# A change to a kernel

A Trainium2 kernel in raw Bass. Each change is traced through the code before it is run; then its result is given, and at the end why.

## The inputs

From the reference program:

~~~python
kernel_name = 'mk_gnn_resnorm_d2_gnn_r8_33d477'
~~~

The reference program's inputs, by name, type and shape:

~~~text
x: float32 [384, 1024]
src: int32 [6528]
dst: int32 [6528]
edge_type_5: int32 [6528]
edge_type_8: int32 [6528]
L0_gnn_edge_type_weights: float32 [4]
L0_gnn_wq: float32 [1024, 1024]
L0_gnn_bq: float32 [1024]
L0_gnn_wk: float32 [1024, 1024]
L0_gnn_bk: float32 [1024]
L0_gnn_wv: float32 [1024, 1024]
L0_gnn_bv: float32 [1024]
L0_gnn_wiq: float32 [1024, 1024]
L0_gnn_biq: float32 [1024]
L0_gnn_wik: float32 [1024, 1024]
L0_gnn_bik: float32 [1024]
L0_gnn_wiv: float32 [1024, 1024]
L0_gnn_biv: float32 [1024]
L0_gnn_wo: float32 [1024, 1024]
L0_gnn_bo: float32 [1024]
L1_gnn_weight: float32 [8, 1024, 1024]
L1_gnn_root: float32 [1024, 1024]
L1_gnn_bias: float32 [1024]
L1_gnn_w_gate: float32 [2048, 1024]
L1_gnn_b_gate: float32 [1024]
~~~

## The kernel

This version passes the check below. Parts that the changes do not touch are left out, as marked.

~~~python
import concourse.bass as bass
from concourse import mybir
from contextlib import ExitStack
F32 = mybir.dt.float32
F32R = mybir.dt.float32r
BF16 = mybir.dt.bfloat16
F16 = mybir.dt.float16
I32 = mybir.dt.int32
ALU = mybir.AluOpType
ACT = mybir.ActivationFunctionType
AX = mybir.AxisListType
P = 128
N = 384
NT = N // P
D = 1024
KT = D // P
H = 16
DH = D // H
E = 6528
EC = E // P
R = 8
EPS = 1e-5
HALF = 512
UNIT = KT * P
RING = 4
U_F1 = 0
U_F2 = 3 * KT
U_V2 = 5 * KT
U_WO = 6 * KT
U_ROOT = 7 * KT
U_REL = 8 * KT
U_GX = U_REL + R * KT
U_GU = U_GX + KT
# ... lines 34 to 44 stand in the diff
PLACES = R * PAIRS
ABSENT = -1e30
# ... lines 47 to 55 stand in the diff
        base = nc.sbuf_base
        base = (base + 31) // 32 * 32
        place = [base]
        def region(size):
            at = place[0]
            place[0] += (size + 31) // 32 * 32
            return at
        def sb(name, cols, dt, at=None, parts=P):
            size = cols * (2 if dt in (BF16, F16) else 4)
            if at is None:
                at = region(size)
            return nc.alloc_sbuf_tensor_at(name, [parts, cols], dt, offset=at)
        raw = sb("raw", RING * UNIT, F32)
        w_hi = sb("w_hi", RING * UNIT, F32R)
        w_lo = sb("w_lo", RING * UNIT, F32R)
        ACTS = KT * N
        z1 = region(2 * 3 * ACTS * 4)
        z1b = z1 + 3 * ACTS * 4
        z2 = region(4 * ACTS * 4 + 6 * P * 4)
        z3 = region(2 * ACTS * 4)
        t1_hi = sb("t1_hi", 3 * ACTS, F32R, z1)
        t1_lo = sb("t1_lo", 3 * ACTS, F32R, z1b)
        early = z1b + 2 * ACTS * 4
        erow_i = sb("erow_i", 4 * P, I32, early, EC)
        erow_h = sb("erow_h", P, I32, early + 4 * P * 4, EC)
        erow_a = sb("erow_a", P, F32, early + 5 * P * 4, EC)
        erow_k = sb("erow_k", 2 * P, I32, early + 6 * P * 4, EC)
        erow_f = sb("erow_f", 3 * P, F32, early + 8 * P * 4, EC)
        no_diag = sb("no_diag", P, F32, early + 11 * P * 4)
        nothing = sb("nothing", PAIRS, F32, z1 + 2 * ACTS * 4)
# ... lines 86 to 95 stand in the diff
        a_lo = sb("a_lo", R * NT * N, F32R, z1)
        x1h_hi = sb("x1h_hi", ACTS, F32R, z1b)
        x1h_lo = sb("x1h_lo", ACTS, F32R, z1b + ACTS * 4)
        rcount = sb("rcount", R * N, F32, z1b + 2 * ACTS * 4)
        u_nat = sb("u_nat", ACTS, F32, z1)
        gated = sb("gated", ACTS, F32, z1 + ACTS * 4)
        fixed = sb("fixed", ACTS, F32, z1 + 2 * ACTS * 4)
        KEY = ACTS // P
        key2 = [sb("key2_a", KEY * P, F32, z2), sb("key2_b", KEY * P, F32, z2 + 2 * ACTS * 4),
                sb("key2_c", (EC - 2 * KEY) * P, F32, z2 + 4 * ACTS * 4 + 3 * P * 4)]
        key3 = [sb("key3_a", KEY * P, F32, z2 + ACTS * 4), sb("key3_b", (EC - KEY) * P, F32, z2 + 3 * ACTS * 4)]
# ... lines 107 to 115 left out
        xt_hi = sb("xt_hi", ACTS, F32R, z3)
        xt_lo = sb("xt_lo", ACTS, F32R, z3 + ACTS * 4)
        v2_hi = sb("v2_hi", ACTS, F32R, z3)
        v2_lo = sb("v2_lo", ACTS, F32R, z3 + ACTS * 4)
        x1t_hi = sb("x1t_hi", ACTS, F32R, z3)
        x1t_lo = sb("x1t_lo", ACTS, F32R, z3 + ACTS * 4)
# ... lines 122 to 127 stand in the diff
        ones = sb("ones", P, F32)
        ones_r = sb("ones_r", P, F32R)
        later = sb("later", P, F32)
        same = sb("same", P, F32)
        cols = sb("cols", 3 * EC, F32)
        C_PAIR, C_PLACE, C_KIND = (i * EC for i in range(3))
# ... lines 134 to 138 left out
        place_at = sb("place_at", 2 * EC, I32)
        mask_value = sb("mask_value", EC, F32)
        kind_value = sb("kind_value", EC, F32)
        most = sb("most", 1, F32)
        counted = sb("counted", 1, I32)
        junk = sb("junk", P, F32)
        bias_col = sb("bias_col", 6 * KT, F32)
# ... lines 146 to 152 stand in the diff
        nhalf = sb("nhalf", NT, F32)
        vare = sb("vare", NT, F32)
        negmean = sb("negmean", NT, F32)
        shift = sb("shift", NT, F32)
        assert place[0] <= nc.sbuf_usable_end, (place[0], nc.sbuf_usable_end)
        bank = [ctx.enter_context(nc.psum_tensor(f"bank{i}", [P, HALF], F32)) for i in range(8)]
        def sem(name):
            return ctx.enter_context(nc.semaphore(name))
        raw_loaded = [sem(f"raw_loaded{j}") for j in range(RING)]
        hi_split = sem("hi_split")
        lo_split = sem("lo_split")
        unit_done = sem("unit_done")
        x_loaded = [sem(f"x_loaded{c}") for c in range(XC)]
        small_loaded = sem("small_loaded")
        rows_made = sem("rows_made")
        rows_stored = sem("rows_stored")
# ... lines 169 to 181 stand in the diff
        const_made = sem("const_made")
        warm_zeros = sem("warm_zeros")
        x_hi = sem("x_hi")
        x_ready = sem("x_ready")
        f_hi = sem("f_hi")
        f_lo = sem("f_lo")
# ... lines 188 to 190 left out
        tw_act = sem("tw_act")
        tw_dve = sem("tw_dve")
        v_summed = sem("v_summed")
        v_hi = sem("v_hi")
        v_ready = sem("v_ready")
        score_done = sem("score_done")
        logit_made = sem("logit_made")
        exp_done = sem("exp_done")
        rsum = sem("rsum")
        prob_ready = sem("prob_ready")
# ... lines 201 to 239 left out
        out_made = sem("out_made")
        stored = sem("stored")
        FIRST_LO = 2
# ... lines 243 to 248 stand in the diff
            return key2[c // KEY][:, c % KEY * P:(c % KEY + 1) * P]
        def key3_row(c):
            return key3[min(c // KEY, 1)][:, (c if c < KEY else c - KEY) * P:(c + 1 if c < KEY else c + 1 - KEY) * P]
        CNT_BANKS = 2
        def turned(t, half):
            return bank[2 * t + half][:, :].rearrange("p (k n) -> p k n", k=KT // 2)
# ... lines 255 to 269 stand in the diff
            p, j = divmod(n, 2 * NT)
            return p, 1 - j // NT, j % NT
        def prob_tile(g, e):
            return prob[2 * (g // NT % 2) + e][:, g % NT * N:(g % NT + 1) * N]
        block = ctx.enter_context(nc.Block())
        @block.sync
        def _(sp):
            for c in range(XC):
                s = slice(c * ACTS // XC, (c + 1) * ACTS // XC)
                sp.dma_start(xt_raw[:, s], x_t[:, s]).then_inc(x_loaded[c], 16)
                if c == 0:
                    sp.dma_start(raw[:, 0:UNIT], weights[0]).then_inc(raw_loaded[0], 16)
            for j in range(1, RING):
                sp.dma_start(raw[:, j * UNIT:(j + 1) * UNIT], weights[j]).then_inc(raw_loaded[j], 16)
            def load(u, j):
# ... lines 285 to 302 stand in the diff
            sp.dma_start(row_bias[:, :], bias.partition_broadcast(P)).then_inc(rb_loaded, 16)
            with sp.Fori(U_REL // RING, U_GU // RING) as i:
                for j in range(RING):
                    load(i * RING + j, j)
            sp.wait_ge(u_made, 2 * NT)
            sp.dma_start(row_bias[:, :], b_gate.partition_broadcast(P)).then_inc(bg_loaded, 16)
# ... lines 309 to 311 left out
            for n in range(2 * NT):
                sp.wait_ge(out_made, n + 1)
                sp.dma_start(out[n // 2][:, n % 2 * HALF:(n % 2 + 1) * HALF],
                             result[:, n * HALF:(n + 1) * HALF]).then_inc(stored, 16)
            sp.wait_ge(stored, 16 * 2 * NT)
        @block.gpsimd
        def _(pool):
            g = nc.gpsimd
            g.memset(ident[:, :], 0.0).then_inc(const_made, 1)
            g.memset(ones[:, :], 1.0).then_inc(const_made, 1)
            g.memset(nhalf[:, :], -0.5).then_inc(const_made, 1)
            g.iota(spare_i[:, 0:1], pattern=[[0, 1]], base=P * PAIRS, channel_multiplier=1).then_inc(const_made, 1)
            g.iota(spare_i[:, 1:2], pattern=[[0, 1]], base=P * PLACES, channel_multiplier=1).then_inc(const_made, 1)
            pool.wait_ge(const_made, 5)
            g.affine_select(out=ident[:, :], in_=ident[:, :], compare_op=ALU.not_equal, fill=1.0, base=0,
                            pattern=[[-1, P]], channel_multiplier=1).then_inc(const_made, 1)
            g.affine_select(out=later[:, :], in_=ones[:, :], compare_op=ALU.is_gt, fill=0.0, base=0,
                            pattern=[[1, P]], channel_multiplier=-1).then_inc(const_made, 1)
            g.memset(nothing[:, :], 0.0).then_inc(const_made, 1)
            g.memset(absent[:, :], ABSENT).then_inc(const_made, 1)
            def split_lo(u, j):
                pool.wait_ge(hi_split, u + 1)
# ... lines 334 to 339 stand in the diff
            for k in range(2):
                pool.dma_start(key_rows[k, :].rearrange("(c p) -> c p", p=P),
                               erow_f[:, k * P:(k + 1) * P]).then_inc(rows_stored, 16)
            pool.wait_ge(rows_stored, 2 * 16)
            for k, rows, landed in ((0, key2, key2_loaded), (1, key3, key3_loaded)):
                at = 0
                for row in rows:
                    pool.dma_start(row[:, :], key_rows[k, at:at + row.shape[1]].partition_broadcast(P)).then_inc(landed, 16)
                    at += row.shape[1]
# ... lines 349 to 368 stand in the diff
                    pool.wait_ge(count_sent, 16 * c)
# ... lines 370 to 393 stand in the diff
            for j in range(RING // 2):
                split_lo(U_ROOT + j, j)
            def inv_std(n):
# ... lines 397 to 401 left out
                g.tensor_tensor(shift[:, t:t + 1], negmean[:, t:t + 1], rstd[:, t:t + 1],
                                ALU.mult).then_inc(shift_made, 1)
# ... lines 404 to 415 left out
        def _(act):
# ... lines 417 to 421 left out
            def split_unit(u):
                if u < UNITS:
                    if u >= RING:
                        act.wait_ge(unit_done, u - RING + 1)
                    split_hi(u, u % RING, u // RING)
# ... lines 427 to 438 left out
            a.activation(tw2[:, :], tw2[:, :], ACT.Exp).then_inc(tw_act, 1)
            act.wait_ge(tw_dve, 2)
            a.activation(tw2[:, :], tw2[:, :], ACT.Ln).then_inc(tw_act, 1)
            def split_next(first_round, j, lead=0):
                act.wait_ge(raw_loaded[j % RING], (first_round + (j - lead) // RING + 2) * 16)
                s = slice(j % RING * UNIT, (j % RING + 1) * UNIT)
                a.activation(w_hi[:, s], raw[:, s], ACT.Copy).then_inc(hi_split, 1)
            def take_tile(u, j):
                act.wait_ge(unit_done, u + 1)
                a.activation(t1_hi[:, bass.ds(u * N, N)], bank[j % RING][:, 0:N], ACT.Identity,
                             bias=bias_col[:, bass.ds(u, 1)]).then_inc(f_hi, 1)
            act.wait_ge(small_loaded, 48)
            with act.Fori(0, 2) as i:
# ... lines 452 to 479 stand in the diff
                for e in range(2):
                    n = 2 * g + e
                    act.wait_ge(logit_made, n + 1)
                    a.activation(prob_tile(g, e), logit_slot(n), ACT.Exp, scale=-1.0, bias=low_at(n),
                                 accum_out=sum_at(n)).then_inc(exp_done, 1)
            def take_pt(u):
                for n in (2 * u, 2 * u + 1):
                    act.wait_ge(p_turned, n + 1)
                    if n >= 2 * NT:
                        act.wait_ge(pv_done, n - 2 * NT + 1)
                    a.activation(pt_slot(pt_hi, n), bank[4 + n % 3][:, 0:N], ACT.Copy).then_inc(pt_hi_made, 1)
            def take_o(p):
# ... lines 492 to 510 stand in the diff
                split_unit(u)
            def apply_norm(n, s, src, done):
                act.wait_ge(shift_made, n + 1)
# ... lines 514 to 516 left out
            def take_x1t(t):
                for half in range(2):
                    act.wait_ge(x1_turned, 2 * t + half + 1)
                    a.activation(x1t_tile(x1t_hi, t, half), turned(t, half), ACT.Copy).then_inc(x1t_hi_made, 1)
            def take_counts(n):
                act.wait_ge(cnt_summed, n + 1)
                r = n % R
                a.activation(rcount[:, r * N:(r + 1) * N], bank[6 + r % CNT_BANKS][:, 0:N],
                             ACT.Copy).then_inc(cnt_taken, 1)
# ... lines 526 to 578 left out
        def _(v):
            d = nc.vector
            chained = [0]
            def after(ins):
                chained[0] += 1
                ins.then_inc(dve, 1)
                v.wait_ge(dve, chained[0])
# ... lines 586 to 593 left out
            def next_lo(u):
                v.wait_ge(lo_split, u)
                v.wait_ge(hi_split, u + 1)
                s = slice(u % RING * UNIT, (u % RING + 1) * UNIT)
                d.tensor_tensor(w_lo[:, s], raw[:, s], w_hi[:, s], ALU.subtract).then_inc(lo_split, 1)
# ... lines 599 to 616 left out
            d.scalar_tensor_tensor(erow_f[:, P:2 * P], rel_row, float(PAIRS), erow_a[:, :],
                                   ALU.mult, ALU.add).then_inc(rows_made, 1)
# ... lines 619 to 622 left out
            d.tensor_tensor(tw2[:, :], tw[:, :], tw3[:, :], ALU.min).then_inc(tw_dve, 1)
            v.wait_ge(tw_act, 1)
            d.tensor_scalar(tw2[:, :], tw2[:, :], 1.0, None, ALU.add).then_inc(tw_dve, 1)
            v.wait_ge(tw_act, 2)
            v.wait_ge(tw_dve, 2)
            after(d.tensor_scalar(tw3[:, :], tw[:, :], 0.0, None, ALU.max))
# ... lines 629 to 634 stand in the diff
                                             no_diag[:, :], ALU.mult, ALU.add)
                if t < NT - 1:
                    after(ins)
                else:
                    ins.then_inc(absent_made, 1)
            after(d.tensor_scalar(same[:, :], later[:, :], LATER - 1.0, 1.0, ALU.mult, ALU.add))
            after(d.tensor_copy(spare[:, :], spare_i[:, :]))
            def take_tile(u):
# ... lines 643 to 645 left out
                else:
                    hi, lo = (t2[:, (u - U_F2) * N:(u - U_F2 + 1) * N] for t2 in (t2_hi, t2_lo))
                d.scalar_tensor_tensor(lo, bank[u % RING][:, 0:N], bias_col[:, u:u + 1], hi,
                                       ALU.add, ALU.subtract).then_inc(f_lo, 1)
            def find_same(row, key, n):
# ... lines 651 to 659 stand in the diff
                v.wait_ge(cols_turned, 3)
                after(d.tensor_copy(cols[:, :], bank[7][:, 0:3 * EC]))
                for k in range(2):
                    after(d.tensor_scalar(to_spare[:, k * EC:(k + 1) * EC], cols[:, k * EC:(k + 1) * EC], -1.0,
                                          spare[:, k:k + 1], ALU.mult, ALU.add))
                kind = cols[:, C_KIND:C_KIND + EC]
                after(d.tensor_scalar(mask_value[:, :], kind, 0.0, tw[:, 0:1], ALU.is_equal, ALU.mult))
                for n in range(1, 4):
                    after(d.tensor_scalar(kind_value[:, :], kind, float(n), tw[:, n:n + 1], ALU.is_equal, ALU.mult))
                    ins = d.tensor_tensor(mask_value[:, :], mask_value[:, :], kind_value[:, :], ALU.add)
                    if n < 3:
# ... lines 671 to 701 stand in the diff
                    n = 2 * g + e
# ... lines 703 to 709 stand in the diff
                v.wait_ge(exp_done, 2 * g + 2)
                d.reciprocal(inverse_at(2 * g, 2), sum_at(2 * g, 2)).then_inc(rsum, 1)
            def take_pt_lo(u):
                for n in (2 * u, 2 * u + 1):
                    v.wait_ge(pt_hi_made, n + 1)
                    d.tensor_tensor(pt_slot(pt_lo, n), bank[4 + n % 3][:, 0:N], pt_slot(pt_hi, n),
                                    ALU.subtract).then_inc(pt_ready, 1)
            def take_o_lo(p):
                v.wait_ge(o_hi_made, p + 1)
# ... lines 719 to 738 stand in the diff
            for t in range(NT):
                ins = d.tensor_tensor(x1[:, t * D:(t + 1) * D], x1[:, t * D:(t + 1) * D], row_bias[:, :],
                                      ALU.add)
                after(ins)
            d.tensor_copy(junk[:, 0:1], sm[:, 0:1]).then_inc(xb_made, 1)
# ... lines 744 to 746 left out
            def norm_stats(t):
                after(d.bn_aggr(mv[:, 2 * t:2 * t + 2], stats[:, 12 * t:12 * t + 12]))
                after(d.tensor_scalar(negmean[:, t:t + 1], mv[:, 2 * t:2 * t + 1], -1.0, None, ALU.mult))
                d.tensor_scalar(vare[:, t:t + 1], mv[:, 2 * t + 1:2 * t + 2], EPS, None,
                                ALU.add).then_inc(var_made, 1)
            def take_x1t_lo(t):
                for half in range(2):
                    v.wait_ge(x1t_hi_made, 2 * t + half + 1)
# ... lines 755 to 832 left out
        def _(pe):
            mm = nc.tensor.matmul
            def three(dst, l_hi, l_lo, r_hi, r_lo, start, stop):
                mm(dst, l_hi, r_hi, start=start, stop=False)
                mm(dst, l_hi, r_lo, start=False, stop=False)
                return mm(dst, l_lo, r_hi, start=False, stop=stop)
            def f_unit(u, j, src_hi, src_lo, at, piecewise=False):
                pe.wait_ge(lo_split, u + 1)
                for k in range(KT):
# ... lines 842 to 845 left out
                    last = three(bank[j % RING][:, 0:N], w_hi[:, w], w_lo[:, w], src_hi[:, m], src_lo[:, m],
# ... lines 847 to 854 left out
            for j in range(1, KT):
                pe.wait_ge(f_lo, j + 1)
                f_unit(j, j, xt_hi, xt_lo, 0)
                if j == 2:
                    pe.wait_ge(rows_made, 3)
                    pe.wait_ge(const_made, 6)
                    for n in range(3):
                        nc.tensor.transpose(bank[7][:, n * EC:(n + 1) * EC], erow_f[:, n * P:(n + 1) * P],
                                            ident[0:EC, 0:EC]).then_inc(cols_turned, 1)
            with pe.Fori(KT // RING, 3 * KT // RING) as i:
                for j in range(RING):
                    pe.wait_ge(f_lo, i * RING + (j + 1))
                    f_unit(i * RING + j, j, xt_hi, xt_lo, 0)
            pe.wait_ge(f_lo, U_F2 + RING - 2 * KT)
            for h in range(2):
                if h == 1:
                    pe.wait_ge(f_lo, U_F2 + RING - KT)
                with pe.Fori(0, KT // RING) as i:
                    for j in range(RING):
                        pe.wait_ge(f_lo, i * RING + (U_F2 + h * KT + j + 1))
# ... lines 875 to 898 stand in the diff
                        last = nc.tensor.transpose(bank[4 + n % 3][:, t * P:(t + 1) * P],
                                                   prob_tile(p * NT + t, e)[:, m * P:(m + 1) * P], ident[:, :])
                    last.then_inc(p_turned, 1)
# ... lines 902 to 918 stand in the diff
                pe.wait_ge(lo_split, u + 1)
                for t in range(NT):
                    if wait_tile:
# ... lines 922 to 961 stand in the diff
                    weigh_v(g - WEIGH)
            pe.wait_ge(pt_ready, 2 * PAIRED)
            for k in range(4):
                n_tile(k * UNIT, o_hi, o_lo, k * N, 2, k == 0, False).then_inc(unit_done, 1)
# ... lines 966 to 969 left out
            for t in range(NT):
                for k in range(KT - 2, KT):
                    if t == 0:
                        pe.wait_ge(lo_split, U_WO + k + 1)
                    last = n_tile(k % RING * UNIT, o_hi, o_lo, k * N, t, False, k == KT - 1)
                    if t == NT - 1 and k < KT - 1:
                        last.then_inc(unit_done, 1)
                last.then_inc(wo_summed if t < NT - 1 else unit_done, 1)
            def turn_x1(t):
                pe.wait_ge(x1_made, t + 1)
                for half in range(2):
                    for q in range(KT // 2):
                        k = half * (KT // 2) + q
                        last = nc.tensor.transpose(turned(t, half)[:, q, :], x1[:, t * D + k * P:t * D + (k + 1) * P],
                                                   ident[:, :])
                    last.then_inc(x1_turned, 1)
            def count(n, with_lo):
# ... lines 987 to 990 left out
                for t in range(NT):
                    m = slice((r * NT + t) * N, (r * NT + t + 1) * N)
                    last = mm(dst, ones_r[:, :], a_hi[:, m], start=t == 0, stop=t == NT - 1 and not with_lo)
                if with_lo:
                    for t in range(NT):
                        m = slice((r * NT + t) * N, (r * NT + t + 1) * N)
                        last = mm(dst, ones_r[:, :], a_lo[:, m], start=False, stop=t == NT - 1)
# ... lines 998 to 1003 left out
            for t in range(NT):
# ... lines 1005 to 1013 left out
                for k in range(2):
                    if t == 0:
                        pe.wait_ge(lo_split, U_ROOT + k + 1)
                    last = n_tile(k * UNIT, x1t_hi, x1t_lo, k * N, t, k == 0, False)
# ... lines 1018 to 1023 left out
            def sum_edges(k, at, with_lo):
                dst = bank[6 + k % 2][:, 0:N]
                for s_ in range(NT):
# ... lines 1027 to 1031 left out
                    last = mm(dst, x1h_lo[:, s], a_hi[:, m], start=False, stop=s_ == NT - 1)
                last.then_inc(agg_done, 1)
            def relations(with_lo):
# ... lines 1035 to 1037 left out
                def weigh_mean(n, k):
                    pe.wait_ge(mean_ready, n + 2)
                    pe.wait_ge(lo_split, n + (U_REL + 1))
                    for t in range(NT):
                        last = n_tile(k % RING * UNIT, mean_hi, mean_lo, k % 2 * N, t, False, False)
# ... lines 1043 to 1056 left out
                for t in range(NT):
                    for k in range(KT - 2, KT):
# ... lines 1059 to 1061 left out
                        last = n_tile(k % RING * UNIT, mean_hi, mean_lo, k % 2 * N, t, False, k == KT - 1)
# ... lines 1063 to 1077 left out
            for k in range(KT):
                n_unit(U_GX + k, x1t_hi, x1t_lo, k, k == 0, False,
                       (lambda t: pe.wait_ge(u_made, 2 * t + 2)) if k == 0 else None)
                for kk in range(2 * k, min(2 * k + 2, KT)):
                    if kk >= 2:
                        pe.wait_ge(ut_ready, kk - 1)
                    for t in range(NT):
                        last = nc.tensor.transpose(
# ... lines 1086 to 1091 left out
            for n in range(2 * NT):
                t, half = divmod(n, 2)
                for k in range(KT - RING, KT):
# ... lines 1095 to 1098 left out
                    last = three(bank[n][:, :], ut_hi[:, l], ut_lo[:, l], w_hi[:, w], w_lo[:, w],
# ... lines 1100 to 1137 left out
~~~

## The check

Each version is built for the chip and then run in the instruction-level simulator with its race detector on. The run must end, and the outputs must be finite and agree with the reference within bounds. A version can fail by a data race, a semaphore race, a deadlock, NaN or inf, wrong values, a read of memory that it has not written, or a refusal by the build. The simulator fills memory that was never written with NaN and refuses most reads of bytes that still belong to an earlier tile.

## Change 1, to the kernel above

~~~diff
--- before.py
+++ after.py
@@ -34,11 +34,12 @@
 UNITS = U_GU + KT
 XC = 4
 WARM_UP = 20
-GROUPS = (0, 10, 20, 30, 40, EC)
-PER_TILE = 5
-MASK_FROM = 5
-COUNT_FROM = 16
-COUNT_BEHIND = 18
+LATE = 26
+EARLY_GROUPS = ((0, 5), (5, 10), (10, 15), (15, 20), (20, LATE))
+LATE_GROUPS = ((26, 31), (31, 36), (36, 41), (41, 46), (46, EC))
+COUNT_GROUPS = EARLY_GROUPS + LATE_GROUPS
+FIND_FROM = 4
+ALONE = 10
 LATER = 256.0
 EXACT = 4096.0
 PAIRS = NT * N
@@ -47,9 +48,14 @@
 SCORE_SCALE = 1.0 / (DH ** 0.5)
 PAIRED = H // 2 * NT
 SLOTS = 8
+SUMS = 16
 TURN = 4
 WEIGH = 5
 TAKE = WEIGH + NT
+SCORE_BEHIND = (6, 8, 10, 12, 17, 19)
+NARROW = 4
+EARLY = len(SCORE_BEHIND)
+V_BANK = (0, 1, 4, 5, 6, 7)
 def build(nc, x_nat, x_t, edges, keys_src, keys_dst, type_w, bias_f, bo, bias, b_gate, weights, out):
     ctx = ExitStack()
     with ctx:
@@ -86,10 +92,9 @@
         absent = sb("absent", PAIRS, F32, z1 + 2 * ACTS * 4 + PAIRS * 4)
         logit_a = sb("logit_a", 2 * NT * N, F32, z1)
         logit_b = sb("logit_b", 2 * N, F32, z1b + 2 * NT * N * 4)
-        prob = [sb(f"prob{i}", NT * N, F32, at) for i, at in
-                enumerate((z1b, z1b + NT * N * 4, z1 + 6 * NT * N * 4, z1 + 7 * NT * N * 4))]
+        prob = [sb(f"prob{i}", NT * N, F32, at) for i, at in enumerate((z1b, z1b + NT * N * 4, z1 + 4 * NT * N * 4, z1 + 5 * NT * N * 4))]
         pt_hi = sb("pt_hi", 2 * NT * N, F32R, z1 + 2 * NT * N * 4)
-        pt_lo = sb("pt_lo", 2 * NT * N, F32R, z1 + 4 * NT * N * 4)
+        pt_lo = sb("pt_lo", 2 * NT * N, F32R, z1 + 6 * NT * N * 4)
         o_hi = sb("o_hi", ACTS, F32R, z1b + ACTS * 4)
         o_lo = sb("o_lo", ACTS, F32R, z1b + 2 * ACTS * 4)
         a_cnt = sb("a_cnt", R * NT * N, F32, z1)
@@ -122,6 +127,8 @@
         mask_at = region(NT * N * 4)
         mask = sb("mask", NT * N, F32, mask_at)
         row_bias = sb("row_bias", D, F32, mask_at)
+        mask_late = sb("mask_late", PAIRS, F32, z3)
+        mask_kept = sb("mask_kept", PAIRS, F32, z3 + PAIRS * 4)
         xt_raw = sb("xt_raw", ACTS, F32, z1)
         zeros = sb("zeros", N, BF16)
         ident = sb("ident", P, F32)
@@ -146,7 +153,7 @@
         tw = sb("tw", 4, F32)
         tw2 = sb("tw2", 4, F32)
         tw3 = sb("tw3", 4, F32)
-        sm = sb("sm", 3 * SLOTS, F32)
+        sm = sb("sm", SLOTS + 2 * SUMS, F32)
         stats = sb("stats", NT * 12, F32)
         mv = sb("mv", NT * 2, F32)
         rstd = sb("rstd", NT, F32)
@@ -169,13 +176,16 @@
         key2_loaded = sem("key2_loaded")
         key3_loaded = sem("key3_loaded")
         absent_made = sem("absent_made")
+        late_cleared = sem("late_cleared")
         mask_cleared = sem("mask_cleared")
         count_cleared = sem("count_cleared")
         same_found = sem("same_found")
         value_made = sem("value_made")
         mask_placed = sem("mask_placed")
+        late_placed = sem("late_placed")
         count_placed = sem("count_placed")
         mask_sent = sem("mask_sent")
+        late_sent = sem("late_sent")
         count_sent = sem("count_sent")
         mask_loaded = sem("mask_loaded")
         a_loaded = sem("a_loaded")
@@ -243,6 +253,8 @@
         key_rows = nc.dram_tensor("key_rows", (2, E), F32, kind="Internal").ap()
         mask_table = nc.dram_tensor("mask_table", (P * PAIRS + P, 1), F32, kind="Internal").ap()
         count_table = nc.dram_tensor("count_table", (P * PLACES + P, 1), F32, kind="Internal").ap()
+        late_table = nc.dram_tensor("late_table", (P * PAIRS + P, 1), F32, kind="Internal").ap()
+        late_image = late_table[0:P * PAIRS, :].rearrange("(p n) a -> p (n a)", p=P)
         mask_image = mask_table[0:P * PAIRS, :].rearrange("(p n) a -> p (n a)", p=P)
         count_image = count_table[0:P * PLACES, :].rearrange("(p n) a -> p (n a)", p=P)
         def key2_row(c):
@@ -255,15 +267,17 @@
         def x1t_tile(x1t, t, half):
             return x1t[:, half * (ACTS // 2):(half + 1) * (ACTS // 2)]\
                 .rearrange("p (k n) -> p k n", k=KT // 2)[:, :, t * P:(t + 1) * P]
+        def score_bank(g, e):
+            return bank[(2 if g < NARROW or g % 2 else 0) + e]
         def logit_slot(n):
             n %= SLOTS
             return logit_a[:, n * N:(n + 1) * N] if n < 2 * NT else logit_b[:, (n - 2 * NT) * N:(n - 2 * NT + 1) * N]
         def low_at(n):
             return sm[:, n % SLOTS:n % SLOTS + 1]
         def sum_at(n, wide=1):
-            return sm[:, SLOTS + n % SLOTS:SLOTS + n % SLOTS + wide]
+            return sm[:, SLOTS + n % SUMS:SLOTS + n % SUMS + wide]
         def inverse_at(n, wide=1):
-            return sm[:, 2 * SLOTS + n % SLOTS:2 * SLOTS + n % SLOTS + wide]
+            return sm[:, SLOTS + SUMS + n % SUMS:SLOTS + SUMS + n % SUMS + wide]
         def pt_slot(pt, n):
             return pt[:, n % (2 * NT) * N:(n % (2 * NT) + 1) * N]
         def turned_tile(n):
@@ -285,18 +299,20 @@
                 sp.wait_ge(lo_split, u - RING + 1)
                 sp.dma_start(raw[:, j * UNIT:(j + 1) * UNIT],
                              weights[bass.ds(u, 1)].rearrange("a p n -> (a p) n")).then_inc(raw_loaded[j], 16)
-            with sp.Fori(1, U_WO // RING + 1) as i:
+            sp.wait_ge(const_made, 9)
+            for r in range(R):
+                load(RING + r, r % RING)
+                sp.dma_start(count_image[:, r * PAIRS:(r + 1) * PAIRS], nothing[:, :]).then_inc(count_cleared, 16)
+            with sp.Fori(1 + R // RING, U_WO // RING + 1) as i:
                 for j in range(RING):
                     load(i * RING + j, j)
             sp.wait_ge(score_done, PAIRED)
             sp.dma_start(x1[:, :], x_nat).then_inc(xres_loaded, 16)
             sp.wait_ge(logit_made, H * NT)
             sp.dma_start(row_bias[:, :], bo.partition_broadcast(P)).then_inc(bo_loaded, 16)
-            for u in range(U_WO + RING, U_ROOT):
-                load(u, u % RING)
             sp.wait_ge(count_sent, 16 * EC)
             sp.dma_start(a_hi[:, :].bitcast(F32), count_image).then_inc(a_loaded, 16)
-            with sp.Fori(U_ROOT // RING, U_REL // RING) as i:
+            with sp.Fori(U_WO // RING + 1, U_REL // RING) as i:
                 for j in range(RING):
                     load(i * RING + j, j)
             sp.wait_ge(xb_made, 1)
@@ -334,6 +350,8 @@
                 s = slice(j * UNIT, (j + 1) * UNIT)
                 g.tensor_tensor(w_lo[:, s], raw[:, s], w_hi[:, s], ALU.subtract).then_inc(lo_split, 1)
             pool.wait_ge(lo_split, FIRST_LO)
+            pool.wait_ge(const_made, 9)
+            pool.dma_start(late_image, absent[:, :]).then_inc(late_cleared, 16)
             for j in range(FIRST_LO, RING):
                 split_lo(j, j)
             pool.wait_ge(rows_made, 3)
@@ -349,20 +367,32 @@
                 if k == 0:
                     pool.wait_ge(absent_made, 1)
                     pool.dma_start(mask_image, absent[:, :]).then_inc(mask_cleared, 16)
-            for r in range(R):
-                pool.dma_start(count_image[:, r * PAIRS:(r + 1) * PAIRS], nothing[:, :]).then_inc(count_cleared, 16)
+            def group_start(groups, c):
+                return [a for a, _ in groups].index(c) if c in [a for a, _ in groups] else None
             def send_mask(c):
-                if c in GROUPS:
-                    pool.wait_ge(mask_placed, GROUPS.index(c) + 1)
+                group = group_start(EARLY_GROUPS, c)
+                if group is not None:
+                    pool.wait_ge(mask_placed, group + 1)
                 if c == 0:
                     pool.wait_ge(mask_cleared, 16)
                 else:
                     pool.wait_ge(mask_sent, 16 * c)
                 g.indirect_dma_start(mask_table, bass.IndirectOffsetOnAxis(ap=place_at[:, c:c + 1], axis=0),
                                      mask_value[:, c:c + 1], None).then_inc(mask_sent, 16)
+            def send_late(c):
+                group = group_start(LATE_GROUPS, c)
+                if group is not None:
+                    pool.wait_ge(late_placed, group + 1)
+                if c == LATE:
+                    pool.wait_ge(late_cleared, 16)
+                else:
+                    pool.wait_ge(late_sent, 16 * (c - LATE))
+                g.indirect_dma_start(late_table, bass.IndirectOffsetOnAxis(ap=place_at[:, c:c + 1], axis=0),
+                                     mask_value[:, c:c + 1], None).then_inc(late_sent, 16)
             def send_count(c):
-                if c in GROUPS:
-                    pool.wait_ge(count_placed, GROUPS.index(c) + 1)
+                group = group_start(COUNT_GROUPS, c)
+                if group is not None:
+                    pool.wait_ge(count_placed, group + 1)
                 if c == 0:
                     pool.wait_ge(count_cleared, 16 * R)
                 else:
@@ -370,24 +400,32 @@
                 g.indirect_dma_start(count_table, bass.IndirectOffsetOnAxis(ap=place_at[:, EC + c:EC + c + 1], axis=0),
                                      found[:, EC + c:EC + c + 1], None, compute_op=ALU.add).then_inc(count_sent, 16)
             pool.wait_ge(value_made, 1)
-            for c in range(EC + COUNT_BEHIND):
-                if c < EC:
-                    send_mask(c)
-                if c >= COUNT_BEHIND:
-                    send_count(c - COUNT_BEHIND)
-                if c == EC - 1:
-                    pool.wait_ge(mask_sent, 16 * EC)
-                    pool.dma_start(mask[:, :], mask_image).then_inc(mask_loaded, 16)
-            pool.wait_ge(lo_split, U_WO)
-            for j in range(RING - 1):
-                split_lo(U_WO + j, j)
+            for c in range(LATE):
+                send_mask(c)
+                if LATE + c < EC:
+                    send_late(LATE + c)
+                send_count(c)
+            pool.wait_ge(mask_sent, 16 * LATE)
+            pool.dma_start(mask[:, :], mask_image).then_inc(mask_loaded, 16)
+            pool.wait_ge(late_sent, 16 * (EC - LATE))
+            pool.wait_ge(unit_done, U_F2)
+            pool.dma_start(mask_late[:, :], late_image).then_inc(mask_loaded, 16)
+            for c in range(LATE, LATE + ALONE):
+                send_count(c)
+            counted_to = LATE + ALONE
             for g_ in range(PAIRED):
                 pool.wait_ge(rsum, g_ + 1)
                 for e in range(2):
                     g.tensor_scalar(prob_tile(g_, e), prob_tile(g_, e), inverse_at(2 * g_ + e), 1.0, ALU.mult,
                                     ALU.mult).then_inc(prob_ready, 1)
-                if g_ == 4:
-                    split_lo(U_WO + RING - 1, RING - 1)
+                if (g_ < EARLY or g_ % 2) and counted_to < EC:
+                    send_count(counted_to)
+                    counted_to += 1
+                if g_ == EARLY - 1:
+                    pool.wait_ge(lo_split, U_WO)
+                    for j in range(RING):
+                        split_lo(U_WO + j, j)
+            assert counted_to == EC
             with pool.Fori(U_WO // RING + 1, U_ROOT // RING) as i:
                 for j in range(RING):
                     split_lo(i * RING + j, j)
@@ -452,28 +490,28 @@
                 for j in range(KT):
                     take_tile(i * KT + j, j)
                     split_next(i * 2, j)
+            act.wait_ge(late_cleared, 16)
             act.wait_ge(mask_cleared, 16)
             act.wait_ge(count_cleared, 16 * R)
             for j in range(KT):
                 take_tile(2 * KT + j, j)
                 split_next(2 * 2, j)
             for i in range(2):
-                act.wait_ge((mask_placed, count_placed)[i], len(GROUPS) - 1)
+                if i == 0:
+                    act.wait_ge(mask_placed, len(EARLY_GROUPS))
+                    act.wait_ge(late_placed, len(LATE_GROUPS))
+                else:
+                    act.wait_ge(count_placed, len(COUNT_GROUPS))
                 for j in range(KT):
                     u = i * KT + j
                     act.wait_ge(unit_done, u + U_F2 + 1)
                     a.activation(t2_hi[:, u * N:(u + 1) * N], bank[j % RING][:, 0:N], ACT.Identity,
                                  bias=bias_col[:, u + U_F2:u + U_F2 + 1]).then_inc(f_hi, 1)
                     split_next(i * 2 + U_F2 // RING, j)
-            for u in range(U_V2 + RING, U_WO + RING - 2):
-                split_unit(u)
-            a.activation(tw2[:, :], tw2[:, :], ACT.Exp).then_inc(tw_act, 1)
-            def take_v(n):
-                a.activation(v2_hi[:, n * HALF:(n + 1) * HALF], bank[n][:, :], ACT.Copy).then_inc(v_hi, 1)
-            for n in range(4):
-                act.wait_ge(v_summed, n // 2 + 1)
-                take_v(n)
-            split_unit(U_WO + RING - 2)
+            def take_v(t):
+                act.wait_ge(*((v_summed, t + 1) if t < NT - 1 else (unit_done, U_WO)))
+                for n in (2 * t, 2 * t + 1):
+                    a.activation(v2_hi[:, n * HALF:(n + 1) * HALF], bank[V_BANK[n]][:, :], ACT.Copy).then_inc(v_hi, 1)
             def softmax(g):
                 if g % NT == 0 and g >= 2 * NT:
                     act.wait_ge(p_turned, 2 * (g - NT))
@@ -492,19 +530,30 @@
                 act.wait_ge(pv_done, 2 * NT * (p + 1))
                 a.activation(o_hi[:, p * N:(p + 1) * N], bank[7][:, 0:N], ACT.Identity,
                              bias=bias_col[:, 5 * KT + p:5 * KT + p + 1]).then_inc(o_hi_made, 1)
+            split_unit(U_V2 + RING)
+            split_unit(U_V2 + RING + 1)
+            a.activation(tw2[:, :], tw2[:, :], ACT.Exp).then_inc(tw_act, 1)
             softmax(0)
-            act.wait_ge(unit_done, U_WO)
-            for n in range(4, 2 * NT):
-                take_v(n)
-            for g in range(1, PAIRED + TAKE):
-                if 0 <= g - TURN < PAIRED:
-                    take_pt(g - TURN)
+            split_unit(U_V2 + RING + 2)
+            softmax(1)
+            softmax(2)
+            split_unit(U_V2 + RING + 3)
+            softmax(3)
+            take_v(0)
+            softmax(4)
+            take_v(1)
+            softmax(5)
+            for j in range(RING - 1):
+                split_unit(U_WO + j)
+            take_v(2)
+            split_unit(U_WO + RING - 1)
+            for g in range(TURN, PAIRED + TAKE):
                 if g >= TAKE and (g - TAKE) % NT == 0:
                     take_o((g - TAKE) // NT)
-                if g < PAIRED:
+                if g - TURN < PAIRED:
+                    take_pt(g - TURN)
+                if EARLY <= g < PAIRED:
                     softmax(g)
-                if g == 2:
-                    split_unit(U_WO + RING - 1)
             act.wait_ge(const_made, 7)
             a.activation(ones_r[:, :], ones[:, :], ACT.Copy).then_inc(ones_made, 1)
             for u in range(U_WO + RING, U_ROOT + 2):
@@ -629,6 +678,7 @@
             after(d.tensor_tensor(tw3[:, :], tw3[:, :], tw2[:, :], ALU.add))
             after(d.tensor_scalar(tw[:, :], tw3[:, :], 1.0 / SCORE_SCALE, None, ALU.mult))
             v.wait_ge(const_made, 9)
+            v.wait_ge(late_cleared, 16)
             after(d.tensor_scalar(no_diag[:, :], ident[:, :], -ABSENT, ABSENT, ALU.mult, ALU.add))
             for t in range(NT):
                 ins = d.scalar_tensor_tensor(absent[:, t * (N + P):t * (N + P) + P], ident[:, :], tw[:, 3:4],
@@ -651,9 +701,12 @@
                 v.wait_ge(same_found, n + 1)
                 d.scalar_tensor_tensor(junk[:, :], row, cols[:, key:key + 1], same[:, :], ALU.is_equal, ALU.mult,
                                        accum_out=found[:, key:key + 1]).then_inc(same_found, 1)
-            def place_group(k, n, placed):
-                s = slice(k + GROUPS[n], k + GROUPS[n + 1])
-                v.wait_ge(same_found, 1 + s.stop)
+            def find_group(k, row, group, n, placed):
+                c0, c1 = group
+                for c in range(c0, c1):
+                    find_same(row(c), k + c, n + c - c0)
+                s = slice(k + c0, k + c1)
+                v.wait_ge(same_found, 1 + n + c1 - c0)
                 after(d.scalar_tensor_tensor(moved[:, s], found[:, s], LATER, to_spare[:, s], ALU.is_ge, ALU.mult))
                 d.tensor_tensor(place_at[:, s], moved[:, s], cols[:, s], ALU.add).then_inc(placed, 1)
             def columns():
@@ -671,31 +724,36 @@
                         after(ins)
                     else:
                         ins.then_inc(value_made, 1)
+            finds = []
+            for n in range(len(EARLY_GROUPS)):
+                finds += [(C_PAIR, key2_row, EARLY_GROUPS[n], mask_placed), (C_PAIR, key2_row, LATE_GROUPS[n], late_placed),
+                          (C_PLACE, key3_row, COUNT_GROUPS[n], count_placed)]
+            for n in range(len(EARLY_GROUPS), len(COUNT_GROUPS)):
+                finds += [(C_PLACE, key3_row, COUNT_GROUPS[n], count_placed)]
             for u in range(U_V2):
                 take_tile(u)
                 next_lo(u + RING)
                 if u == 2:
                     columns()
-                for k, row, first, loaded, pieces, placed in (
-                        (C_PAIR, key2_row, MASK_FROM, key2_loaded, len(key2), mask_placed),
-                        (C_PLACE, key3_row, COUNT_FROM, key3_loaded, len(key3), count_placed)):
-                    i = u - first
-                    if i == 0:
-                        v.wait_ge(loaded, 16 * pieces)
-                    if 0 <= i < EC // PER_TILE:
-                        c1 = EC if i == EC // PER_TILE - 1 else (i + 1) * PER_TILE
-                        for c in range(i * PER_TILE, c1):
-                            find_same(row(c), k + c, k + c)
-                        if c1 in GROUPS:
-                            place_group(k, GROUPS.index(c1) - 1, placed)
-            for u in range(U_V2 + RING, U_WO):
-                next_lo(u)
-            v.wait_ge(mask_loaded, 16)
-            def take_v_lo(n):
-                s = slice(n * HALF, (n + 1) * HALF)
-                v.wait_ge(v_hi, n + 1)
-                d.tensor_tensor(v2_lo[:, s], bank[n][:, :], v2_hi[:, s],
-                                ALU.subtract).then_inc(v_ready, 1)
+                i = u - FIND_FROM
+                if i == 0:
+                    v.wait_ge(key2_loaded, 16 * len(key2))
+                if i == 2:
+                    v.wait_ge(key3_loaded, 16 * len(key3))
+                if 0 <= i < len(finds):
+                    key, row, group, placed = finds[i]
+                    find_group(key, row, group, sum(c1 - c0 for _, _, (c0, c1), _ in finds[:i]), placed)
+            v.wait_ge(mask_loaded, 32)
+            d.scalar_tensor_tensor(mask_kept[:, :], mask_late[:, :], ABSENT / 2, mask[:, :], ALU.is_le, ALU.mult)
+            after(d.scalar_tensor_tensor(mask_late[:, :], mask_late[:, :], ABSENT / 2, mask_late[:, :],
+                                         ALU.is_gt, ALU.mult))
+            after(d.tensor_tensor(mask[:, :], mask_kept[:, :], mask_late[:, :], ALU.add))
+            def take_v_lo(t):
+                for n in (2 * t, 2 * t + 1):
+                    s = slice(n * HALF, (n + 1) * HALF)
+                    v.wait_ge(v_hi, n + 1)
+                    d.tensor_tensor(v2_lo[:, s], bank[V_BANK[n]][:, :], v2_hi[:, s],
+                                    ALU.subtract).then_inc(v_ready, 1)
             def logits(g):
                 v.wait_ge(score_done, g + 1)
                 for e in range(2):
@@ -703,7 +761,7 @@
                     if n >= SLOTS:
                         v.wait_ge(exp_done, n - SLOTS + 1)
                     t = g % NT
-                    d.tensor_tensor_reduce(logit_slot(n), bank[n % 4][:, 0:N], mask[:, t * N:(t + 1) * N],
+                    d.tensor_tensor_reduce(logit_slot(n), score_bank(g, e)[:, 0:N], mask[:, t * N:(t + 1) * N],
                                            -SCORE_SCALE, -ABSENT * 10, ALU.add, ALU.min,
                                            low_at(n)).then_inc(logit_made, 1)
             def sums(g):
@@ -719,20 +777,33 @@
                 s = slice(p * N, (p + 1) * N)
                 d.scalar_tensor_tensor(o_lo[:, s], bank[7][:, 0:N], bias_col[:, 5 * KT + p:5 * KT + p + 1],
                                        o_hi[:, s], ALU.add, ALU.subtract).then_inc(o_ready, 1)
-            for n in range(4):
-                take_v_lo(n)
+            next_lo(U_V2 + RING)
+            next_lo(U_V2 + RING + 1)
             logits(0)
+            next_lo(U_V2 + RING + 2)
             logits(1)
-            for n in range(4, 2 * NT):
-                take_v_lo(n)
-            for g in range(PAIRED + TAKE):
-                if 0 <= g - TURN < PAIRED:
-                    take_pt_lo(g - TURN)
+            sums(0)
+            logits(2)
+            sums(1)
+            next_lo(U_V2 + RING + 3)
+            logits(3)
+            sums(2)
+            take_v_lo(0)
+            sums(3)
+            logits(4)
+            take_v_lo(1)
+            sums(4)
+            logits(5)
+            sums(5)
+            take_v_lo(2)
+            for g in range(TURN, PAIRED + TAKE):
                 if g >= TAKE and (g - TAKE) % NT == 0:
                     take_o_lo((g - TAKE) // NT)
-                if 2 <= g + 1 < PAIRED:
+                if EARLY <= g + 1 < PAIRED:
                     logits(g + 1)
-                if g < PAIRED:
+                if g - TURN < PAIRED:
+                    take_pt_lo(g - TURN)
+                if EARLY <= g < PAIRED:
                     sums(g)
             v.wait_ge(xres_loaded, 16)
             v.wait_ge(bo_loaded, 16)
@@ -875,24 +946,26 @@
                         f_unit(i * RING + (U_F2 + h * KT + j), j, t1_hi, t1_lo, h * ACTS)
             def scores(g):
                 p, t = divmod(g, NT)
-                if g >= 2:
-                    pe.wait_ge(logit_made, 2 * g - 2)
+                if g == 0:
+                    pe.wait_ge(f_lo, U_V2 + RING)
+                elif g == NARROW:
+                    pe.wait_ge(v_ready, 2)
                 else:
-                    pe.wait_ge(v_ready, 2 * g + 2)
+                    pe.wait_ge(logit_made, 2 * g if g < NARROW else 2 * (g - 1))
                 sq = slice(p * N + t * P, p * N + (t + 1) * P)
                 sk = slice(ACTS + p * N, ACTS + (p + 1) * N)
                 for n, (l, r) in enumerate(((t2_hi, t2_hi), (t2_hi, t2_lo), (t2_lo, t2_hi))):
                     for e in range(2):
                         q = slice(DH * e, DH * (e + 1))
-                        last = mm(bank[(2 * g + e) % 4][:, 0:N], l[q, sq], r[q, sk], start=n == 0, stop=n == 2)
+                        last = mm(score_bank(g, e)[:, 0:N], l[q, sq], r[q, sk], start=n == 0, stop=n == 2)
                 last.then_inc(score_done, 1)
             def turn_p(u):
-                if u == 0:
-                    pe.wait_ge(v_ready, 2 * NT)
                 for n in (2 * u, 2 * u + 1):
                     p, e, m = turned_tile(n)
                     if n >= 3:
                         pe.wait_ge(pt_ready, n - 2)
+                    else:
+                        pe.wait_ge(v_ready, n + 3)
                     for t in range(NT):
                         if n % (2 * NT) == 0:
                             pe.wait_ge(prob_ready, 2 * (p * NT + t + 1))
@@ -902,17 +975,19 @@
             def weigh_v(u):
                 for n in (2 * u, 2 * u + 1):
                     p, e, m = turned_tile(n)
+                    if n == 0:
+                        pe.wait_ge(v_ready, 2 * NT)
                     if n % (2 * NT) == 0 and p >= 1:
                         pe.wait_ge(o_ready, p)
                     pe.wait_ge(pt_ready, n + 1)
                     sv = slice(m * D + p * P, m * D + p * P + (e + 1) * DH)
                     three(bank[7][0:(e + 1) * DH, 0:N], v2_hi[:, sv], v2_lo[:, sv], pt_slot(pt_hi, n), pt_slot(pt_lo, n),
                           m == 0, m == NT - 1).then_inc(pv_done, 1)
-            def n_tile(w0, l_hi, l_lo, at, t, start, stop):
+            def n_tile(w0, l_hi, l_lo, at, t, start, stop, banks=range(2 * NT)):
                 s = slice(at + t * P, at + (t + 1) * P)
                 for half in range(2):
                     w = slice(w0 + half * HALF, w0 + (half + 1) * HALF)
-                    last = three(bank[2 * t + half][:, :], l_hi[:, s], l_lo[:, s], w_hi[:, w],
+                    last = three(bank[banks[2 * t + half]][:, :], l_hi[:, s], l_lo[:, s], w_hi[:, w],
                                  w_lo[:, w], start, stop)
                 return last
             def n_unit(u, l_hi, l_lo, k, start, stop, wait_tile=None, at=0):
@@ -922,40 +997,41 @@
                         wait_tile(t)
                     last = n_tile(u % RING * UNIT, l_hi, l_lo, at + k * N, t, start, stop)
                 last.then_inc(unit_done, 1)
+            def v_tile(k, t):
+                return n_tile(k % RING * UNIT, t1_hi, t1_lo, 2 * ACTS + k * N, t, k == 0, k == KT - 1, V_BANK)
+            def scores_behind(tiles):
+                if tiles in SCORE_BEHIND:
+                    scores(SCORE_BEHIND.index(tiles))
+            pe.wait_ge(f_lo, U_V2 + RING - 2)
+            for k in range(RING):
+                pe.wait_ge(lo_split, U_V2 + k + 1)
+                for t in range(NT):
+                    last = v_tile(k, t)
+                    if t == NT - 1:
+                        last.then_inc(unit_done, 1)
+                    scores_behind(k * NT + t + 1)
             for t in range(NT):
-                if t < NT - 1:
-                    pe.wait_ge(f_lo, U_V2 + RING - 2 + 2 * t)
-                for k in range(2):
+                for k in range(RING, KT):
                     if t == 0:
                         pe.wait_ge(lo_split, U_V2 + k + 1)
-                    last = n_tile(k * UNIT, t1_hi, t1_lo, 2 * ACTS + k * N, t, k == 0, False)
+                    last = v_tile(k, t)
                     if t == NT - 1:
                         last.then_inc(unit_done, 1)
-            for k in range(2, KT - 2):
-                n_unit(U_V2 + k, t1_hi, t1_lo, k, False, False, at=2 * ACTS)
-            for t in range(NT):
-                for k in range(KT - 2, KT):
-                    if t == NT - 1 and k == KT - 1:
-                        scores(0)
-                        scores(1)
-                    if t == 0:
-                        pe.wait_ge(lo_split, U_V2 + k + 1)
-                    last = n_tile(k % RING * UNIT, t1_hi, t1_lo, 2 * ACTS + k * N, t, False, k == KT - 1)
-                    if t == NT - 1 and k < KT - 1:
-                        last.then_inc(unit_done, 1)
-                last.then_inc(v_summed if t < NT - 1 else unit_done, 1)
+                    elif k == KT - 1:
+                        last.then_inc(v_summed, 1)
+                    scores_behind((RING + t) * NT + t + k - RING + 1)
             first_wo = PAIRED - 1
-            for g in range(PAIRED + WEIGH):
+            for g in range(TURN, PAIRED + WEIGH):
                 k = g - first_wo
-                if g + 2 < PAIRED:
-                    scores(g + 2)
                 if 0 <= k < 4:
                     pe.wait_ge(logit_made, 2 * PAIRED)
                     pe.wait_ge(o_ready, k + 1)
                     pe.wait_ge(lo_split, U_WO + k + 1)
                     n_tile(k * UNIT, o_hi, o_lo, k * N, 0, k == 0, False)
-                if 0 <= g - TURN < PAIRED:
+                if g - TURN < PAIRED:
                     turn_p(g - TURN)
+                if EARLY <= g + 2 < PAIRED:
+                    scores(g + 2)
                 if 0 <= k < 4:
                     n_tile(k * UNIT, o_hi, o_lo, k * N, 1, k == 0, False)
                 if g >= WEIGH:
~~~

### Trace

1. Hunks in diff order.
- Constants: `GROUPS` becomes `EARLY_GROUPS`, `LATE_GROUPS`, `COUNT_GROUPS`; `SUMS`, `SCORE_BEHIND`, `NARROW`, `V_BANK` are added.
- `prob[2]`, `prob[3]` and `pt_lo` swap places in z1.
- `mask_late` and `mask_kept` lie on z3; `sm` becomes 40 columns.
- Semaphores `late_cleared`, `late_placed`, `late_sent`; DRAM `late_table`.
- `score_bank`, `sum_at`, `inverse_at`.
- SP: count clears move here; loads 52..55 move behind the count wait.
- Pool: late clear, three interleaved sends, late counts among the probabilities, all four U_WO splits.
- ACT: clear waits, `take_v`, early softmaxes, loop order.
- DVE: `late_cleared` wait, `finds`, mask merge, early logits and sums, loop order.
- PE: `scores`, `turn_p`, `weigh_v`, `v_tile`, scores behind V tiles.

2. Bytes in z1. NT*N*4 = 4608. `logit_a` 0..9216, `pt_hi` 9216..18432, `prob[2]` 18432..23040, `prob[3]` 23040..27648, `pt_lo` 27648..36864. They are disjoint and end at z1b. The V operand `t1_hi[:, 2*ACTS:]` occupies 24576..36864. Does an early softmax overwrite it? `prob_tile(4,1)` is 24576..26112 (k=0), `prob_tile(5,1)` is 26112..27648 (k=1). Softmax 4 follows `scores(4)`, after tile 17; k=0 and k=1 finish by tile 6. `pt_lo` is first written after `take_v_lo(2)`, hence after `unit_done` 48. In z1b `prob[0]`, `prob[1]` and `logit_b` use 0..12288, while V's lo half starts at 24576. Closed.

3. Clears. `const_made` reaches 9 (3 memsets, 2 iotas, 2 selects, 2 memsets). The late clear reads `absent` after 9; DVE edits `absent` only after `v.wait_ge(late_cleared, 16)`. Pool reaches that DMA after `lo_split` 2; the lines where DVE makes the first two lo splits are left out. SP clears counts from `nothing` after 9. ACT waits for all three clears before takes 16..23, which overwrite `nothing` and `absent`. Closed on the printed lines.

4. SP loads: 4..11, then Fori 3..12 gives 12..51, later Fori 13..15 gives 52..63. None is lost or doubled. The wait for `count_sent` 816 now precedes load 52. The count sends need `rsum` 24, and the probability phase needs only units up to 51. No cycle.

5. Finds: 20 entries, u = 4..23. The running n makes 26+25+51 = 102 finds, each group waiting for 1+n+width, as the old cumulative numbering did. Early and late placement ends at u=17, counts at u=23. ACT writes `t2_hi` first half after 5 and 5 placements, second half after `count_placed` 10; DVE's own lo writes start at u=24, after every find. Group starts match: counts at 0,5,10,15,20,26,31,36,41,46. Closed.

6. Mask meaning. A later edge must win. The late table is cleared to ABSENT everywhere, the early one holds the diagonal. A late value above ABSENT/2 replaces the early value; otherwise the early one stays. The products of 0 and -1e30 are finite zeros. Spare rows fit the size P*PAIRS+P. Closed.

7. `mask_late` on z3 (4608 bytes inside `xt_hi`). The pool waits for `unit_done` 24, so units 0..23 have read xt. `take_v(0)` overwrites z3 after softmax 3, which depends on logits issued after the merge has been waited for. `mask_loaded` is only awaited at 32, the full sum.

8. Merge on DVE. The first instruction writes `mask_kept` and has no increment; the second overwrites `mask_late` that the first reads, and is wrapped in `after`; the third reads both. Is `mask_kept` ready? The Trainium skill calls the Vector queue strict FIFO and says an intervening DVE op or a semaphore removes the stale read; both stand between first and third. The write after read between first and second has only queue order, with identical element order. A strict detector might object, since `find_same` waits even for `junk`. This remains the thinnest spot.

9. V tiles. The wait f_lo 42 means 38 takes (offset 4, consistent with the old 42 and 44), so banks 0 and 1 are free. Banks 4..7 serve the other tiles; bank 7's transposes were copied at u=2. `scores(0)` waits 44, so banks 2 and 3 are free and t2 is complete. Tile numbers: 3k+t+1 to 12, then 12+4t+(k-4)+1. Scores fall at 6, 8, 10, 12, 17, 19.

10. Score banks. g=0..3 use 2,3 and g=1..3 wait logit_made 2g. g=4 uses 0,1 and waits v_ready 2. g=5 uses 2,3 and waits 8 (g=3 taken). g=6 uses 0,1 and waits 10 (g=4 taken). g=23 waits 44. All reads precede the overwrites.

11. Early order for a cycle. Splits 44..47 need unit_done 41..44, met after tiles 3, 6, 9, 12. PE at scores(1) needs logits(0): DVE needs hi 45 and 46, both available after tile 6. Scores(2) needs logits(1) behind `next_lo(46)`: ACT does softmax(0), then split 46 on tile 9, already issued. Scores(3) needs logits(2) behind sums(0), met. Tile 16 needs lo_split 48: `next_lo(47)` follows ACT softmax(2) and unit_done 44, which is raised before scores(3). Scores(4) needs `take_v_lo(0)`, behind sums(2) and ACT softmax(3), met by logits(3). `take_v(1)` needs tile 20, behind scores(5), which waits 8. No cycle. Splits 48..51 need unit_done 45..48, raised by t=2 tiles.

12. Slots. `sm`: 8+16+16 = 40. `inverse_at` for g reuses g-8. Sums(11) overwrites g=3's inverse; softmax(9) waited p_turned 12, whose tiles needed prob_ready through g=5. Sums(14) overwrites g=6; softmax(12) waited p_turned 18, covering g=8. Closed. `low_at` keeps the exp_done n-7 wait.

13. Turns. n=0,1,2 use banks 4,5,6 and wait v_ready 3,4,5, exactly the takes of those banks. Bank 7 waits 6 in `weigh_v`. Later turns wait pt_ready n-2.

14. Main loop. PE g=4: turn_p(0), scores(6). DVE g=5: logits(6). PE g=7: turn_p(3) needs prob_ready 12 and pt_ready 5; then scores(9) needs 16, given by DVE g=6; weigh_v(2) gives pv_done 6. ACT g=8 takes o(0), DVE g=8 its lo, PE g=8 weigh_v(3) needs o_ready 1. ACT g=9 softmax needs p_turned 12, raised by turn_p(5) in PE g=9 before scores(11). PE g=23: logit_made 48 comes from DVE g=22. Pool at g_=5 waits for hi_split 52, which needs unit_done 48 and no probability past g=5. No cycle.

15. Pool counts: 26 + 10 + 6 + 9 (odd 7..23) = 51, so the assertion holds. `split_lo` 48..51 follows lo_split 48, in order.

16. Weighing: no missing wait or cycle was found. The riskiest new accesses are the bare first merge instruction, whose write of `mask_kept` is closed by the `after` on the second, and the probabilities over `t1_hi`, closed by the score waits behind tile 17. The forecast is a pass, with a data race at the merge as the main residual risk.

Verdict before the run: it passes the check (chance of passing: 77 in 100).

### Result

The version passed the check. It also gave the right result on a Trainium2 chip.

## Why change 1 passed

A near version failed with a data race:

~~~text
RaceCondition: Single-core race (core 0)
WRITE(sm_127) without proper synchronization with prior op READ(sm_127) which is Pool instruction #115, but this WRITE is only synchronized with Pool instructions through #17.
Prior Instruction I-778 :  PL TensorScalarPtr wait:S[rsum]>=1 out=[dt.float32@prob0_64_set:[[1152, 128], [1, 384]]] in=[dt.float32@prob0_64_set:[[1152, 128], [1, 384]], dt.float32@sm_127_set+16:[[24, 128], [1, 1]], 1] op0=AluOpType.mult reverse0=False op1=AluOpType.mult reverse1=False apply_transpose=False is_tensor_scalar_addr=False is_scalar_tensor_tensor=False is_tensor_tensor_scan=False negate_second_output=False  update:S[prob_ready]++1
[cut]
~~~

From that version to this one:

~~~diff
--- before.py
+++ after.py
@@ -49,4 +49,5 @@
 PAIRED = H // 2 * NT
 SLOTS = 8
+SUMS = 16
 TURN = 4
 WEIGH = 5
@@ -153,5 +154,5 @@
         tw2 = sb("tw2", 4, F32)
         tw3 = sb("tw3", 4, F32)
-        sm = sb("sm", 3 * SLOTS, F32)
+        sm = sb("sm", SLOTS + 2 * SUMS, F32)
         stats = sb("stats", NT * 12, F32)
         mv = sb("mv", NT * 2, F32)
@@ -275,7 +276,7 @@
             return sm[:, n % SLOTS:n % SLOTS + 1]
         def sum_at(n, wide=1):
-            return sm[:, SLOTS + n % SLOTS:SLOTS + n % SLOTS + wide]
+            return sm[:, SLOTS + n % SUMS:SLOTS + n % SUMS + wide]
         def inverse_at(n, wide=1):
-            return sm[:, 2 * SLOTS + n % SLOTS:2 * SLOTS + n % SLOTS + wide]
+            return sm[:, SLOTS + SUMS + n % SUMS:SLOTS + SUMS + n % SUMS + wide]
         def pt_slot(pt, n):
             return pt[:, n % (2 * NT) * N:(n % (2 * NT) + 1) * N]
~~~

The place most easily broken is the reuse of the reciprocal slots in `sm`. DVE's `sums(g)` writes `inverse_at(2 * g, 2)`, and Pool reads it in `g.tensor_scalar(prob_tile(g_, e), ...)`. The change issues `sums(4)` and `sums(5)` before any `take_pt_lo`.

With period `SLOTS` = 8, `sums(4)` rewrites columns 16 and 17, which Pool reads for group 0. `exp_done` does not order it after Pool, since nothing `softmax(4)` waits on depends on what Pool raises with or after that multiply. The near version's message shows this: the prior read is Pool's first multiply, `wait:S[rsum]>=1`, at `sm_127_set+16` in rows of 24. The writer is not named; it is likely the reciprocal of `sums(4)`.

In the kernel before the change, `take_pt_lo(0)` stood before `sums(4)`. It follows `p_turned`, whose turns needed `prob_ready` 6.

`SUMS = 16` makes the reuse distance eight groups. `sums(8)` to `sums(10)` overwrite groups 0 to 2, after `softmax(6)` waited `p_turned` 6, hence `prob_ready` 6. `sums(11)` overwrites group 3, after `softmax(9)` waited `p_turned` 12, hence `prob_ready` 12.

The deciding rule comes from the message: a write needs a synchronized path from the earlier read on another engine. The Trainium skill agrees that engines are ordered only by semaphores.

The trace in hindsight. The forecast was right. Step 12 decided it: `sm` holds 8+16+16 = 40 columns, and a reciprocal slot returns only after eight groups, when `p_turned` has passed on Pool's reads. It spelled out `sums(11)` and `sums(14)`; `sums(8)` to `sums(10)` close by the same chain. Step 8 called the merge the thinnest spot and step 16 named it the main residual risk, while the near version failed at the slots of step 12. The result settles step 8's doubt for the detector only: the first merge instruction without an increment is accepted. Step 3 rested in part on left-out lines, and said so.

To carry over. When a pipeline's first rounds are issued ahead of the stage that used to follow the consumer, recompute for every rotating slot which wait orders the producer's rewrite after the other engine's last read, and size the ring for the new distance.
